# A change to a kernel

A Trainium2 kernel in raw Bass. Each change is traced through the code before it is run; then its result is given, and at the end why.

## The inputs

From the reference program:

~~~python
kernel_name = 'mk_xattn_ffn_d2_seqx_r8_28faa9'
~~~

The reference program's inputs, by name, type and shape:

~~~text
x: float32 [4, 512, 128]
ctx_1024: float32 [4, 77, 128]
mask_BxSxS2_ik0: int32 [4, 512, 77]
L0_xattn_fm_w: float32 [8, 8]
L0_xattn_fm_b: float32 [8]
L0_xattn_fc_w: float32 [128, 256]
L0_xattn_fc_b: float32 [128]
L0_ffn_gate_W: float32 [128, 8]
L0_ffn_W1: float32 [8, 128, 64]
L0_ffn_b1: float32 [8, 64]
L0_ffn_W2: float32 [8, 64, 128]
L0_ffn_b2: float32 [8, 128]
L0_ffn_Ws1: float32 [128, 64]
L0_ffn_bs1: float32 [64]
L0_ffn_Ws2: float32 [64, 128]
L0_ffn_bs2: float32 [128]
L0_ffn_route_scale: float32 []
L1_xattn_Wq: float32 [128, 128]
L1_xattn_bq: float32 [128]
L1_xattn_Wk: float32 [128, 128]
L1_xattn_bk: float32 [128]
L1_xattn_Wv: float32 [128, 128]
L1_xattn_bv: float32 [128]
L1_xattn_Wo: float32 [128, 128]
L1_xattn_bo: float32 [128]
L1_ffn_gate_w: float32 [8, 128]
L1_ffn_gate_up_w: float32 [8, 1024, 128]
L1_ffn_down_w: float32 [8, 128, 512]
~~~

## The kernel

This version passes the check below. Parts that the changes do not touch are left out, as marked.

~~~python
from contextlib import ExitStack
import concourse.bass as bass
from concourse import mybir
F32 = mybir.dt.float32
F32R = mybir.dt.float32r
BF16 = mybir.dt.bfloat16
I32 = mybir.dt.int32
ALU = mybir.AluOpType
ACT = mybir.ActivationFunctionType
AX = mybir.AxisListType
P = 128
NB, SEQ, D = 4, 512, 128
NI = SEQ // P
KEYS = 77
HEADS, HD, FD = 16, 8, 16
GH = 4
NG = HEADS // GH
GK = GH * KEYS
R = P // GH
E0, H0 = 8, 64
E1, F1 = 8, 512
NT = NB * NI
CH = 2
ROWS = NT * P
NBLK = CH * NT + E1 - 1
EPS = 1e-5
BIG = 3.0e38
SCALE = float(D) ** -0.5
UNUSED = -1.0e4
RING = 4
STEPS = NB * NG
def maxima(G, part):
    if part == 2:
        return [(NB - 1, n) for n in range(NI)] if G == 2 * NG - 1 else []
    if G < 2 * NG:
        b, n = G // NG + 1, NI * (G % NG) + 2 * part
    elif G < 3 * NG - 1:
        b, n = NB - 1, NI * (G % NG + 1) + 2 * part
    else:
        return []
    return [(b, n), (b, n + 1)]
TURN_MAX = {NG - 1: 1, 2 * NG - 1: 2, 3 * NG - 2: 3}
TURN_KEYS = {2: 1, NG: 2, 2 * NG + 1: 3}
TURN_XN = {1: 2, NG + 1: 3}
EARLY = 2
ACT_APPLY = ((3, 0), (3, 1))
GR = 32
FC_ROW = 3 * E0 + 1
BR = 3 * GR
HOT_POOL = range(18, 23)
HOT_ACT = range(23, 32)
AHEAD = 2
ACT_Y = 1
RING_D = 4
HOT_ORDER = [0, 1, 23, 2, 3, 24, 4, 5, 18, 6, 7, 25, 8, 9, 26, 10, 11, 19, 12, 27, 13, 14, 28, 20, 15, 16, 29, 17, 21, 30, 31, 22]
XR = 4
UNROLL = 8
PACK = 6
LOOP0 = 4
LOOP1 = LOOP0 + (NBLK - 1 - LOOP0) // UNROLL * UNROLL
LAST_Y = NBLK - 3
def two_layer_kernel(nc, A, out):
    with ExitStack() as ctx:
        def sem(name):
            return ctx.enter_context(nc.semaphore(name))
        def sb(name, shape, dt=F32, at=ctx):
            return at.enter_context(nc.sbuf_tensor(name, shape, dt))
        ps = ctx.enter_context(nc.psum_tensor("ps", [P, 8, 512], F32))
        bank = [ps[:, i, :] for i in range(8)]
        x = sb("x", [P, NB, NI, D])
        xn = sb("xn", [P, NB, NI, D])
        xnT = sb("xnT", [P, NB, SEQ])
        stats = sb("stats", [P, NB, NI, 6])
        mv = sb("mv", [P, NB, NI, 2])
        rstd = sb("rstd", [P, NB, NI])
        ident = sb("ident", [P, P])
        identb = sb("identb", [P, P], BF16)
        neghalf = sb("neghalf", [P, NI])
        bo = sb("bo", [P, D])
        pack1 = sb("pack1", [P, E0 * H0 + H0 + E0 + 4 * D + 4])
        W1 = pack1[:, 0:E0 * H0]
# ... lines 82 to 123 left out
        oT = sb("oT", [P, 2, SEQ], at=l0)
        ctxT = sb("ctxT", [P, NB * KEYS], at=l0)
        pack0 = sb("pack0", [P, P + 2 + GH], at=l0)
        Wz = pack0[:, 0:P]
        fmb = pack0[:, P:P + 1]
        sgn = pack0[:, P + 1:P + 2]
        maskJ = pack0[:, P + 2:P + 2 + GH]
        bz = sb("bz", [P, 1], at=l0)
        warm = sb("warm", [P, 1], at=l0)
        KT = sb("KT", [P, NB * KEYS], at=l0)
        VT = sb("VT", [P, NB * KEYS], at=l0)
        mx = sb("mx", [P, 2, NI, HEADS], at=l0)
        mT = sb("mT", [HEADS, 2, SEQ], at=l0)
        rec = sb("rec", [P, 2, NI, GH], at=l0)
        on = sb("on", [P, 2, NI, HEADS * FD], at=l0)
        onT = sb("onT", [P, NI, 2, P], at=l0)
        l0.close()
        mlp = ExitStack()
        hraw = sb("hraw", [P, 2, SEQ], at=mlp)
        hg = sb("hg", [P, 2, 4, SEQ], at=mlp)
        hs = sb("hs", [P, 2, SEQ // 2], at=mlp)
        gT3 = sb("gT3", [BR, NB, SEQ], BF16, at=mlp)
        mlp.close()
        r_hot = sb("r_hot", [P, CH * NT, P], BF16)
        dist = sb("dist", [P, RING_D, P], BF16)
        b_hot = sb("b_hot", [P, CH * NT, NBLK], BF16)
        gl = sb("gl", [P, 2, F1])
        hh = sb("hh", [P, 2, F1])
        hhT = sb("hhT", [P, 2, 4, P])
        xg = sb("xg", [P, XR, D])
        xghi = sb("xghi", [P, 2, P], F32R)
        xglo = sb("xglo", [P, 2, P], F32R)
        yb = sb("yb", [P, 2, D])
        yl = sb("yl", [P, 3, D])
        m_kq = sb("m_kq", [1, NBLK * E1])
        scm = sb("scm", [P, 2, NI])
        shift = sb("shift", [P, 2, NI])
        nmean = sb("nmean", [P, NI])
        nmr = sb("nmr", [P, 2, NB, NI])
        pr = sb("pr", [P, NB, NI, KEYS])
        prT = sb("prT", [KEYS, 2, SEQ])
        srec = sb("srec", [P, 2, NI])
        uphi = sb("uphi", [P, E1 * 2 * F1], F32R)
        dnT = sb("dnT", [P, E1 * F1])
        onehot = sb("onehot", [P, CH, NT, E1])
        wgt = sb("wgt", [P, CH, NT])
        cnt = sb("cnt", [P, NT + 1, E1], BF16)
        lower = sb("lower", [P, P], BF16)
        onesb = sb("onesb", [P, P], BF16)
        before = sb("before", [P, E1, E1])
        iota_k = sb("iota_k", [P, NBLK])
        iota_kb = sb("iota_kb", [P, NBLK], BF16)
        iota_r = sb("iota_r", [P, P], BF16)
        token = sb("token", [P, CH * NT])
        minus = sb("minus", [P, CH * NT])
        pad_row = sb("pad_row", [P, NBLK])
        m_ni = sb("m_ni", [P, 2, E1], I32)
        m_bb = sb("m_bb", [P, E1])
        m_ce = sb("m_ce", [P, E1])
        m_lt = sb("m_lt", [P, E1, E1])
        m_at = sb("m_at", [P, NT, E1])
        m_pos = sb("m_pos", [P, CH * NT])
        m_posi = sb("m_posi", [P, 3, CH * NT], I32)
        m_posf = sb("m_posf", [P, CH * NT])
        m_blk = sb("m_blk", [P, CH * NT], BF16)
        m_pe = sb("m_pe", [P, CH, NT, E1])
        m_k = m_kq[0:1, :].rearrange("p (k e) -> p k e", e=E1)
        m_kf = sb("m_kf", [1, NBLK])
        blk_e = sb("blk_e", [1, NBLK], I32)
        m_pack = sb("m_pack", [1, NBLK])
        blk_es = sb("blk_es", [1, NBLK + PACK], I32)
        used = sb("used", [1, 1], I32)
        row_i = sb("row_i", [P, 4, NBLK], I32)
        row_f = sb("row_f", [P, NBLK])
        src_row = sb("src_row", [P, NBLK], I32)
        dst_row = sb("dst_row", [P, NBLK], I32)
        yc = [xn[:, :, :, :], xnT[:, :, :].rearrange("p b (i d) -> p b i d", i=NI)]
        xn_dram = nc.dram_tensor("xn_dram", (ROWS, D), F32, kind="Internal").ap()
        y_dram = nc.dram_tensor("y_dram", (CH * ROWS + NBLK * P, D), F32, kind="Internal").ap()
        XT3 = (5, 0, 5, 0)
        def load_sem(name):
            return sem("ld_" + name)
        ld_x = [load_sem(f"x{b}") for b in range(NB)]
        ld_l0, ld_ctx, ld_w, ld_small, ld_mask = (load_sem(n) for n in ("l0", "ctx", "w", "small", "mask"))
        ld_up = [load_sem(f"up{e}") for e in range(E1)]
        ld_dn = [load_sem(f"dn{e}") for e in range(E1)]
        stored = sem("stored")
        pool_ident, pool_const, pool_moe, pool_mask, pool_pad, pool_kb = (
            sem("pool_" + n) for n in ("ident", "const", "moe", "mask", "pad", "kb"))
        pool_rstd, pool_bias = sem("pool_rstd"), sem("pool_bias")
        dve_route = sem("dve_route")
        dve_zero, pool_zero, pool_qh = sem("dve_zero"), sem("pool_zero"), sem("pool_qh")
        dve_link = sem("dve_link")
        dve_bz, pe_kz, act_kst, pe_vt, act_vx = (sem(n) for n in ("dve_bz", "pe_kz", "act_kst", "pe_vt", "act_vx"))
        pe_fold, dve_fold = sem("pe_fold"), sem("dve_fold")
        dve_mv, dve_xn, pe_xT, xT_ready = sem("dve_mv"), sem("dve_xn"), sem("pe_xT"), sem("act_xT")
        pe_z, act_qs = sem("pe_z"), sem("act_qs")
        pe_max, dve_max, pe_nmT, act_mT = (sem(n) for n in ("pe_max", "dve_max", "pe_nmT", "act_mT"))
        shifted = [[sem(f"shifted{h}{g}") for g in range(NG)] for h in range(2)]
        pe_sc, act_ex, pe_av, act_oT, pe_T, dve_on, pe_onT, act_onT, pe_fc = (
            sem(n) for n in ("pe_sc", "act_ex", "pe_av", "act_oT", "pe_T", "dve_on", "pe_onT", "act_onT", "pe_fc"))
        dve_x = sem("dve_x")
        pe_lg, act_lg, dve_g, pe_gT, dve_gT, pe_G, pe_h, act_h, dve_hg, pe_y = (
            sem(n) for n in ("pe_lg", "act_lg", "dve_g", "pe_gT", "dve_gT", "pe_G", "pe_h", "act_h", "dve_hg", "pe_y"))
        pe_s1, dve_s1, act_s1, pe_pT, act_pT, pe_o1 = (sem(n) for n in ("pe_s1", "dve_s1", "act_s1", "pe_pT", "act_pT", "pe_o1"))
        xn2_ready = [[sem(f"xn{k}{b}") for b in range(NB)] for k in (2, 3)]
        act_hi, dve_lo = sem("act_hi"), sem("dve_lo")
        dve_cnt, pe_rank, dve_hot, pe_inv, dve_idx = (sem(n) for n in ("dve_cnt", "pe_rank", "dve_hot", "pe_inv", "dve_idx"))
        pe_xg, dve_xg, pe_up, act_gl, dve_h, pe_hT, act_hT, pe_y1, dve_y1 = (
            sem(n) for n in ("pe_xg", "dve_xg", "pe_up", "act_gl", "dve_h", "pe_hT", "act_hT", "pe_y1", "dve_y1"))
        dve_posf, dve_bhot, dve_rhot, pool_rhot, act_rhot, act_dist, dve_src = (
            sem(n) for n in ("dve_posf", "dve_bhot", "dve_rhot", "pool_rhot", "act_rhot", "act_dist", "dve_src"))
        xn_stored = sem("xn_stored")
        gathered = [sem(f"gathered{r}") for r in range(XR)]
        scattered = [sem("scattered0"), sem("scattered1")]
        y_loaded = [[sem(f"y_loaded{c}{b}") for b in range(NB)] for c in range(CH)]
        act_y, act_y1, dve_y, dve_out = sem("act_y"), sem("act_y1"), sem("dve_y"), sem("dve_out")
        x_dram = A["x"].rearrange("b (p i) d -> b p i d", p=P)
        out_dram = out.rearrange("b (p i) d -> b p i d", p=P)
        mask_dram = A["mask_BxSxS2_ik0"].rearrange("b (p i) k -> b p i k", p=P)
        xn_rows = xn_dram.rearrange("(p n) d -> p n d", p=P)
        y_rows = y_dram[0:CH * ROWS, :].rearrange("(p c n) d -> p c n d", p=P, c=CH)
        def row(name):
            return A[name].rearrange("(a n) -> a n", a=1)
        def col(name):
            return A[name].rearrange("(n a) -> n a", a=1)
        def everywhere(name, n=P):
            return A[name].partition_broadcast(n)
        block = ctx.enter_context(nc.Block())
        N_SMALL = 8
        @block.sync
        def _(sp):
            sp.dma_start(x[:, 0, 0:2, :], x_dram[0][:, 0:2, :]).then_inc(ld_x[0], 16)
            sp.dma_start(x[:, 0, 2:4, :], x_dram[0][:, 2:4, :]).then_inc(ld_x[0], 16)
            sp.dma_start(pack0[:, :], A["pack0"]).then_inc(ld_l0, 16)
            sp.dma_start(ctxT[:, :], A["ctx_1024"]).then_inc(ld_ctx, 16)
            for b in range(1, NB):
# ... lines 261 to 271 left out
            def up_weights(e):
                sp.dma_start(uplo[:, 2 * F1 * e:2 * F1 * (e + 1)].bitcast(F32), A["up"][e]).then_inc(ld_up[e], 16)
# ... lines 274 to 290 left out
            sp.wait_ge(dve_hot, 1)
            filled = sp.value_load(used[0:1, 0:1], min_val=CH * NT, max_val=NBLK)
            sp.wait_ge(scattered[0], (filled + 1) // 2 * 16)
            sp.wait_ge(scattered[1], filled // 2 * 16)
            for b in range(NB):
                for c in range(CH):
                    sp.dma_start(yc[c][:, b, :, :], y_rows[:, c, b * NI:(b + 1) * NI, :]).then_inc(y_loaded[c][b], 16)
            for b in range(NB):
# ... lines 299 to 302 left out
            sp.wait_ge(stored, 16 * NB)
        def wide(ap, *shape):
            return ap.to_broadcast(list(shape))
        @block.gpsimd
        def _(g):
            link = [0]
            def ordered(ins):
                link[0] += 1
                ins.then_inc(pool_const, 1)
                g.wait_ge(pool_const, link[0])
            def band(t, pattern, mult, width, base=0):
                ordered(g.affine_select(out=t, in_=t, compare_op=ALU.is_ge, fill=0.0, base=base,
                                        pattern=pattern, channel_multiplier=mult))
                ordered(g.affine_select(out=t, in_=t, compare_op=ALU.is_ge, fill=0.0, base=width - 1 - base,
                                        pattern=[[-s, n] for s, n in pattern], channel_multiplier=-mult))
            def layernorm_rstd(k, b):
                g.wait_ge(dve_mv, k * NB + b + 1)
                ordered(g.tensor_scalar(rstd[:, b, :], mv[:, b, :, 1], EPS, None, ALU.add))
                power = g.tensor_tensor(rstd[:, b, :], rstd[:, b, :], neghalf[:, :], ALU.pow)
                if (k, b) in ACT_APPLY:
                    ordered(power)
                    ordered(g.tensor_scalar(nmean[:, :], mv[:, b, :, 0], -1.0, None, ALU.mult))
                    g.tensor_tensor(nmr[:, k - 2, b, :], nmean[:, :], rstd[:, b, :], ALU.mult).then_inc(pool_rstd, 1)
                else:
                    power.then_inc(pool_rstd, 1)
# ... lines 328 to 333 left out
            def spread_keys(b, g0, g1):
                n = g1 - g0
                g.tensor_tensor(kb[:, b, g0:g1, :].bitcast(F32R).rearrange("p g (j k) -> p g j k", j=GH),
                                wide(kst[:, g0:g1, b * KEYS:(b + 1) * KEYS].unsqueeze(2), P, n, GH, KEYS),
                                wide(maskJ[:, :].unsqueeze(1).unsqueeze(3), P, n, GH, KEYS), ALU.mult).then_inc(pool_kb, 1)
            def round_queries(b, q):
                if b >= 2:
                    g.wait_ge(pe_max, HEADS * (b - 1))
                g.wait_ge(act_qs, NG * b + q + 1)
                g.tensor_copy(qh[:, b % 2, q, :], qs[:, b, q, :]).then_inc(pool_qh, 1)
# ... lines 344 to 358 left out
            spread_keys(3, 0, NG)
            ordered(g.iota(iota8[:, :, :], pattern=[[0, NT], [-1, E0]], base=E0, channel_multiplier=0,
                           allow_small_or_imprecise_dtypes=True))
            for part in range(3):
                ordered(g.memset(selGt[:, part, :], 1.0))
                band(selGt[:, part, :], [[1, 4 * P]], -H0, H0, base=H0 * E0 * part)
            ordered(g.tensor_tensor(selGt[:, 0, :], selGt[:, 0, :], selGt[:, 1, :], ALU.add))
            ordered(g.tensor_tensor(selGt[:, 0, :], selGt[:, 0, :], selGt[:, 2, :], ALU.add))
# ... lines 367 to 386 left out
            g.memset(Vo[:, :, D:D + 1], 1.0).then_inc(pool_moe, 1)
            layernorm_rstd(1, 0)
            layernorm_rstd(1, 1)
            g.wait_ge(dve_fold, 4)
            g.tensor_tensor(maskb[:, :, :].rearrange("p b (i k) -> p b i k", i=NI),
                            maskb[:, :, :].rearrange("p b (i k) -> p b i k", i=NI),
                            wide(keyc[:, :].rearrange("p (b i k) -> p b i k", b=NB, i=1), P, NB, NI, KEYS), ALU.add)\
                .then_inc(pool_mask, 1)
            for b in range(2, NB):
                layernorm_rstd(1, b)
            def const(t, value=None, **iota):
                if value is not None:
                    ordered(g.memset(t, value))
                else:
                    ordered(g.iota(t, allow_small_or_imprecise_dtypes=True, **iota))
            const(lower[:, :], 1.0)
            ordered(g.affine_select(out=lower[:, :], in_=lower[:, :], compare_op=ALU.is_gt, fill=0.0, base=0,
                                    pattern=[[1, P]], channel_multiplier=-1))
            const(onesb[:, :], 1.0)
            const(cnt[:, NT, :], 0.0)
            const(before[:, :, :], 1.0)
            ordered(g.affine_select(out=before[:, :, :], in_=before[:, :, :], compare_op=ALU.is_gt, fill=0.0, base=0,
                                    pattern=[[1, E1], [-1, E1]], channel_multiplier=0))
            const(iota_k[:, :], pattern=[[1, NBLK]], base=0, channel_multiplier=0)
            const(iota_r[:, :], pattern=[[1, P]], base=0, channel_multiplier=0)
            const(iota_kb[:, :], pattern=[[1, NBLK]], base=0, channel_multiplier=0)
            const(token[:, 0:1], pattern=[[0, 1]], base=P, channel_multiplier=1)
            ordered(g.tensor_scalar(token[:, 0:1], token[:, 0:1], 1.0 / 64, None, ALU.mult))
            for w in (1, 2, 4, 8, 16):
                ordered(g.tensor_scalar(token[:, w:2 * w], token[:, 0:w], float(2 ** w), None, ALU.mult))
            ordered(g.tensor_scalar(minus[:, :], token[:, :], -1.0, None, ALU.mult))
            g.iota(pad_row[:, :], pattern=[[P, NBLK]], base=CH * ROWS, channel_multiplier=1,
                   allow_small_or_imprecise_dtypes=True).then_inc(pool_pad, 1)
            for b in range(NB):
                layernorm_rstd(2, b)
            for b in range(NB):
                layernorm_rstd(3, b)
            def gather(k):
                if k >= XR:
                    g.wait_ge(pe_xg, k - XR + 1)
                g.indirect_dma_start(xg[:, k % XR, :], None, xn_dram,
                                     bass.IndirectOffsetOnAxis(ap=src_row[:, k:k + 1], axis=0)).then_inc(gathered[k % XR], 16)
            def scatter(k):
                if k >= LAST_Y:
                    g.wait_ge(act_y1, k - LAST_Y + 1)
                else:
                    g.wait_ge(dve_y1, k + 1)
                g.indirect_dma_start(y_dram, bass.IndirectOffsetOnAxis(ap=dst_row[:, k:k + 1], axis=0),
                                     yl[:, k - LAST_Y, :] if k >= LAST_Y else yb[:, k % 2, :], None).then_inc(scattered[k % 2], 16)
            g.wait_ge(dve_posf, 1)
            for n in HOT_POOL:
                g.tensor_scalar(r_hot[:, n, :], iota_r[:, :], m_posf[:, n:n + 1], token[:, n:n + 1],
                                ALU.is_equal, ALU.mult).then_inc(pool_rhot, 1)
            g.wait_ge(dve_src, 1)
            g.wait_ge(xn_stored, 16 * NB)
            for k in range(NBLK):
                gather(k)
                if k == XR + 2:
                    g.wait_ge(dve_idx, 1)
                if k >= XR + 2:
                    scatter(k - XR - 2)
            for k in range(NBLK - XR - 2, NBLK):
                scatter(k)
        @block.vector
        def _(v):
            link = [0]
            routed = [0]
            def step(ins):
                if routed[0]:
                    routed[0] += 1
                    ins.then_inc(dve_route, 1)
                else:
                    link[0] += 1
                    ins.then_inc(dve_link, 1)
            def settle():
                if routed[0] > 1:
                    v.wait_ge(dve_route, routed[0] - 1)
                else:
                    v.wait_ge(dve_link, link[0])
# ... lines 466 to 475 left out
            def layernorm_apply(k, b):
                v.wait_ge(pool_rstd, k * NB + b + 1)
                for i in range(NI):
                    v.tensor_scalar(xn[:, b, i, :], x[:, b, i, :], mv[:, b, i, 0:1], rstd[:, b, i:i + 1],
                                    ALU.subtract, ALU.mult).then_inc(dve_xn if k < 2 else xn2_ready[k - 2][b], 1)
            def first_best(t0, t1, src, best, onehot_):
                t, n = slice(t0, t1), t1 - t0
                def w(i):
                    return wide(r_m[:, i, t].unsqueeze(2), P, n, E0)
                step(v.tensor_reduce(r_m[:, best, t], src[:, t, :], AX.X, ALU.max))
                settle()
# ... lines 487 to 494 left out
            def second_best(t0, t1):
                t = slice(t0, t1)
                step(v.scalar_tensor_tensor(out=r_a[:, t, :], in0=r_o1[:, t, :], scalar=-BIG, in1=r_s[:, t, :],
                                            op0=ALU.mult, op1=ALU.add))
                settle()
                first_best(t0, t1, r_a, 2, r_o2)
            def best_weights(t0, t1):
                m, t = r_m, slice(t0, t1)
                step(v.tensor_tensor(m[:, 4, t], m[:, 0, t], m[:, 2, t], ALU.add))
                settle()
                step(v.reciprocal(m[:, 5, t], m[:, 4, t]))
                settle()
                step(v.tensor_tensor(m[:, 0, t], m[:, 0, t], m[:, 5, t], ALU.mult))
                step(v.tensor_tensor(m[:, 2, t], m[:, 2, t], m[:, 5, t], ALU.mult))
                settle()
            def max_of(b, n):
                g, i = divmod(n, NI)
                v.wait_ge(pe_max, HEADS * b + n + 1)
                if n == 0 and b >= 2:
                    v.wait_ge(pe_nmT, NG + b - 2)
                v.tensor_reduce(mx[:, b % 2, i, GH * g:GH * g + GH],
                                bank[4 + n % 2][:, 0:GK].rearrange("p (j k) -> p j k", j=GH), AX.X, ALU.max).then_inc(dve_max, 1)
            def normalise(G):
# ... lines 518 to 524 left out
                v.tensor_tensor(on[:, b % 2, :, GH * FD * g:GH * FD * (g + 1)].rearrange("p i (j f) -> p i j f", j=GH),
                                o[:, :, :, 0:FD], wide(rec[:, G % 2, :, :].unsqueeze(3), P, NI, GH, FD),
                                ALU.mult).then_inc(dve_on, 1)
            def fold(n):
                v.wait_ge(pe_fold, n + 1)
                if n < 2:
                    v.tensor_scalar((KT, VT)[n][:, :], bank[4][:, 0:NB * KEYS], bqkv[:, 1 + n:2 + n], None, ALU.add).then_inc(dve_fold, 1)
                elif n < 4:
                    v.tensor_copy((keyA, keyc)[n - 2][:, :], bank[4][:, 0:NB * KEYS]).then_inc(dve_fold, 1)
                else:
                    v.wait_ge(ld_small, 16 * N_SMALL)
                    v.tensor_tensor(Vo[:, :, 0:D], bank[4][0:KEYS, :].rearrange("k (b d) -> k b d", b=NB),
                                    wide(bo[0:KEYS, :].unsqueeze(1), KEYS, NB, D), ALU.add).then_inc(dve_fold, 1)
            def gate_scores(part, t0, t1):
                t = slice(t0, t1)
                v.wait_ge(act_lg, part + 1)
                step(v.tensor_scalar(r_s[:, t, :], r_s[:, t, :], 1.0, None, ALU.add))
                settle()
                step(v.reciprocal(r_s[:, t, :], r_s[:, t, :]))
                settle()
                step(v.tensor_scalar(r_s[:, t, :], r_s[:, t, :], route_scale[:, 0:1], None, ALU.mult))
                settle()
            def gate_parts(t0, t1):
                t, n = slice(t0, t1), t1 - t0
                step(v.tensor_tensor(r_o1[:, t, :], r_o1[:, t, :], wide(r_m[:, 0, t].unsqueeze(2), P, n, E0), ALU.mult))
                step(v.tensor_tensor(r_o2[:, t, :], r_o2[:, t, :], wide(r_m[:, 2, t].unsqueeze(2), P, n, E0), ALU.mult))
                settle()
                step(v.tensor_tensor(g3r[:, t, :], r_o1[:, t, :], r_o2[:, t, :], ALU.add))
# ... lines 553 to 561 left out
                settle()
                v.tensor_copy(g3[:, t, 1:3, 0:3 * E0], wide(g3[:, t, 0:1, 0:3 * E0], P, n, 2, 3 * E0)).then_inc(dve_g, 1)
            def attention_out(b):
                v.wait_ge(pe_fc, b + 1)
                v.tensor_tensor(x[:, b, :, :].rearrange("p i d -> p (i d)"), bank[0 if b == NB - 2 else 7],
                                x[:, b, :, :].rearrange("p i d -> p (i d)"), ALU.add).then_inc(dve_x, 1)
                v.wait_ge(dve_x, b + 1)
                layernorm_stats(b)
# ... lines 570 to 611 left out
            def copy_gates(b):
                v.wait_ge(pe_gT, b + 1)
                v.tensor_copy(gT3[:, b, :], bank[7 if b >= 2 else 5].bitcast(BF16)[0:BR, 0:SEQ]).then_inc(dve_gT, 1)
            def gated(b, c):
                n = 4 * b + c
                if c == 0 and b >= 2:
                    v.wait_ge(pe_y, b - 1)
                v.wait_ge(act_h, 5 * b + c + 1)
                v.wait_ge(pe_G, n + 1)
                v.tensor_tensor(hg[:, b % 2, c, :], hraw[:, n % 2, :], bank[3 + n % 2], ALU.mult).then_inc(dve_hg, 1)
            def moe_out(b):
                v.wait_ge(pe_y, b + 1)
                xs = x[:, b, :, :].rearrange("p (a i) d -> p a (i d)", a=2)
                v.tensor_tensor(xs, ps[:, 5:7, 0:2 * D], xs, ALU.add).then_inc(dve_x, 1)
                v.wait_ge(dve_x, NB + b + 1)
                layernorm_stats(b)
            def low_weights(e):
                cols = slice(2 * F1 * e, 2 * F1 * (e + 1))
                v.wait_ge(act_hi, e + 1)
                v.tensor_tensor(uplo[:, cols], uplo[:, cols].bitcast(F32), uphi[:, cols].bitcast(F32), ALU.subtract)\
                    .then_inc(dve_lo, 1)
# ... lines 633 to 673 left out
            def softmax_shift(b):
                v.wait_ge(pe_s1, b + 1)
                if b >= 2:
                    v.wait_ge(act_s1, NI * (b - 1))
                step(v.tensor_reduce(scm[:, b % 2, :], bank[1 + b % 2][:, 0:NI * KEYS].rearrange("p (i k) -> p i k", i=NI),
                                     AX.X, ALU.max))
                settle()
                v.tensor_scalar(shift[:, b % 2, :], scm[:, b % 2, :], -BIG / 2, -SCALE, ALU.max, ALU.mult).then_inc(dve_s1, 1)
# ... lines 682 to 716 left out
            settle()
            step(v.tensor_tensor(r_a[:, :, :], lg, wide(r_m[:, 0, :].unsqueeze(2), P, NT, E1), ALU.subtract))
            settle()
            def chosen(src, onehot_):
                step(v.scalar_tensor_tensor(out=r_b[:, :, :], in0=src, scalar=0.0, in1=iota8[:, :, :],
                                            op0=ALU.is_equal, op1=ALU.mult))
                settle()
                step(v.tensor_reduce(r_m[:, 1, :], r_b[:, :, :], AX.X, ALU.max))
                settle()
                step(v.tensor_tensor(onehot_[:, :, :], r_b[:, :, :], wide(r_m[:, 1, :].unsqueeze(2), P, NT, E1), ALU.is_equal))
                settle()
            chosen(r_a[:, :, :], r_o1)
# ... lines 729 to 732 left out
            v.wait_ge(dve_g, EARLY + 2)
            step(v.tensor_tensor(r_s[:, :, :], r_a[:, :, :], wide(r_m[:, 2, :].unsqueeze(2), P, NT, E1), ALU.subtract))
            settle()
            chosen(r_s[:, :, :], r_o2)
# ... lines 737 to 739 left out
            v.wait_ge(act_lg, EARLY + 2)
            step(v.tensor_scalar(r_m[:, 4, :], r_m[:, 3, :], 1.0, None, ALU.add))
            settle()
            step(v.reciprocal(wgt[:, 0, :], r_m[:, 4, :]))
# ... lines 744 to 746 left out
            v.wait_ge(pool_pad, 1)
            v.wait_ge(pe_rank, 1)
            step(v.tensor_scalar(m_ni[:, 0, :], rank[:, NT, :], float(P - 1), None, ALU.add))
            settle()
            step(v.tensor_scalar(m_ni[:, 1, :], m_ni[:, 0, :], 7, None, ALU.logical_shift_right))
            settle()
            step(v.tensor_tensor(m_lt[:, :, :], wide(m_ni[:, 1, :].unsqueeze(1), P, E1, E1), before[:, :, :], ALU.mult))
            settle()
            step(v.tensor_reduce(m_bb[:, :], m_lt[:, :, :], AX.X, ALU.add))
            settle()
            step(v.tensor_tensor(m_ce[:, :], m_bb[:, :], m_ni[:, 1, :], ALU.add))
            step(v.scalar_tensor_tensor(out=m_at[:, :, :], in0=wide(m_bb[:, :].unsqueeze(1), P, NT, E1), scalar=float(P),
                                        in1=rank[:, 0:NT, :], op0=ALU.mult, op1=ALU.add))
            settle()
            step(v.tensor_tensor(m_pe[:, :, :, :], onehot[:, :, :, :], wide(m_at[:, :, :].unsqueeze(1), P, CH, NT, E1), ALU.mult))
            settle()
            step(v.tensor_reduce(m_pos[:, :].rearrange("p (c t) -> p c t", c=CH), m_pe[:, :, :, :], AX.X, ALU.add))
            settle()
            step(v.tensor_copy(m_posi[:, 0, :], m_pos[:, :]))
            settle()
            step(v.tensor_scalar(m_posi[:, 1, :], m_posi[:, 0, :], P - 1, None, ALU.bitwise_and))
            step(v.tensor_scalar(m_posi[:, 2, :], m_posi[:, 0, :], 7, None, ALU.logical_shift_right))
            settle()
            v.tensor_copy(m_posf[:, :], m_posi[:, 1, :]).then_inc(dve_posf, 1)
            step(v.tensor_copy(m_blk[:, :], m_posi[:, 2, :]))
            settle()
            v.tensor_tensor(b_hot[:, :, :], wide(m_blk[:, :].unsqueeze(2), P, CH * NT, NBLK),
                            wide(iota_kb[:, :].unsqueeze(1), P, CH * NT, NBLK), ALU.is_equal).then_inc(dve_bhot, 1)
            v.wait_ge(dve_posf, 1)
            for n in range(HOT_POOL[0]):
                v.tensor_scalar(r_hot[:, n, :], iota_r[:, :], m_posf[:, n:n + 1], token[:, n:n + 1],
                                ALU.is_equal, ALU.mult).then_inc(dve_rhot, 1)
            step(v.tensor_tensor(m_k[:, :, :], wide(m_ce[0:1, :].unsqueeze(1), 1, NBLK, E1),
                                 wide(iota_k[0:1, :].unsqueeze(2), 1, NBLK, E1), ALU.is_le))
            settle()
            step(v.tensor_reduce(m_kf[:, :], m_k[:, :, :], AX.X, ALU.add))
            v.wait_ge(pe_inv, 1)
            found = bank[5][:, 0:NBLK]
            bits = found.bitcast(I32)
            high, low, dhigh, dlow = (row_i[:, i, :] for i in range(4))
            step(v.tensor_scalar(high, bits, 12, (P - 1) * NT, ALU.logical_shift_right, ALU.bitwise_and))
            step(v.tensor_scalar(low, bits, 23, NT - 1, ALU.logical_shift_right, ALU.bitwise_and))
            settle()
            v.tensor_tensor(src_row[:, :], high, low, ALU.bitwise_or).then_inc(dve_src, 1)
            settle()
            step(v.tensor_scalar(m_kf[:, :], m_kf[:, :], float(E1 - 1), None, ALU.min))
            settle()
            step(v.tensor_copy(blk_e[:, :], m_kf[:, :]))
            step(v.tensor_copy(used[:, :], m_ce[0:1, E1 - 1:E1]))
            end = NBLK - PACK + 3
            body = slice(LOOP0, end)
            step(v.tensor_copy(m_pack[:, body], m_kf[:, LOOP0 - 2:end - 2]))
            for j in range(1, PACK):
                settle()
                step(v.scalar_tensor_tensor(out=m_pack[:, body], in0=m_kf[:, LOOP0 - 2 + j:end - 2 + j],
                                            scalar=float(E1 ** j), in1=m_pack[:, body], op0=ALU.mult, op1=ALU.add))
            settle()
            v.tensor_copy(blk_es[:, body], m_pack[:, body]).then_inc(dve_hot, 1)
            step(v.tensor_scalar(dhigh, bits, 11, (P - 1) * CH * NT, ALU.logical_shift_right, ALU.bitwise_and))
            step(v.tensor_scalar(dlow, bits, 23, CH * NT - 1, ALU.logical_shift_right, ALU.bitwise_and))
            step(v.scalar_tensor_tensor(out=row_f[:, :], in0=found, scalar=0.0, in1=pad_row[:, :], op0=ALU.is_equal, op1=ALU.mult))
            settle()
# ... lines 809 to 811 left out
            def split_xg(k, s):
                v.wait_ge(pe_xg, k + 1)
                v.tensor_copy(xghi[:, s, :], bank[7][:, 0:P]).then_inc(dve_xg, 1)
                v.wait_ge(dve_xg, 2 * k + 1)
                v.tensor_tensor(xglo[:, s, :], bank[7][:, 0:P], xghi[:, s, :].bitcast(F32), ALU.subtract).then_inc(dve_xg, 1)
            def gate_up(k, s, first=False):
                v.wait_ge(act_gl, k + 1)
                if not first:
                    v.wait_ge(pe_hT, k - 1)
                v.tensor_tensor(hh[:, s, :], gl[:, s, :], bank[2 + s], ALU.mult).then_inc(dve_h, 1)
            def copy_y(k, s, first=False):
                v.wait_ge(pe_y1, k + 1)
                if not first:
                    v.wait_ge(scattered[s], 8 * k - 8 * s)
                v.tensor_copy(yb[:, s, :], bank[6][:, 0:D]).then_inc(dve_y1, 1)
            def block_step(k, s, first=False):
                split_xg(k + 1, 1 - s)
                copy_y(k - 2, s, first)
                gate_up(k, s)
# ... lines 831 to 842 left out
            def first_rows(b):
                v.wait_ge(y_loaded[0][b], 16)
                for i in range(NI):
                    v.scalar_tensor_tensor(out=x[:, b, i, :], in0=yc[0][:, b, i, :], scalar=wgt[:, 0, b * NI + i:b * NI + i + 1],
                                           in1=x[:, b, i, :], op0=ALU.mult, op1=ALU.add).then_inc(dve_y, 1)
# ... lines 848 to 866 left out
        def _(s):
            def copy_xT(k, b, src):
                s.wait_ge(pe_xT, k * NB + b + 1)
                s.activation(xnT[:, b, :], src, ACT.Copy).then_inc(xT_ready, 1)
            s.wait_ge(ld_l0, 16)
            s.activation(warm[:, 0:1], fmb, ACT.Exp)
            s.wait_ge(dve_bz, 1)
            s.wait_ge(pe_kz, 1)
            def keys(g):
                s.activation(kst[:, g, 0:NB * KEYS], bank[3 + g][:, 0:NB * KEYS], ACT.Exp, bias=bz[:, 0:1], scale=sgn)\
                    .then_inc(act_kst, 1)
            def copy_vx(b):
                s.wait_ge(pe_vt, b + 1)
                s.activation(Vx[0:KEYS, b, :], bank[6 if b == 0 else 7][0:KEYS, :], ACT.Copy).then_inc(act_vx, 1)
            def queries(b, g0, n):
                s.wait_ge(pe_z, b + 1)
                s.activation(qs[:, b, g0:g0 + n, :], ps[:, g0:g0 + n, :], ACT.Exp, bias=bz[:, 0:1], scale=sgn).then_inc(act_qs, n)
            def copy_mT0(g):
                s.wait_ge(pe_nmT, g + 1)
                if g >= 2:
                    s.wait_ge(shifted[0][g - 2], 16)
                s.activation(mT[0:GH, g % 2, :], bank[7][0:GH, :], ACT.Copy, scale=-1.0).then_inc(act_mT, 1)
            def copy_mT(b):
                s.wait_ge(pe_nmT, NG + b)
                if b <= 2:
                    s.wait_ge(shifted[0][NG - 1 if b == 1 else NG - 2], 16)
                s.activation(mT[:, b % 2, :], bank[4][0:HEADS, :], ACT.Copy, scale=-1.0).then_inc(act_mT, 1)
            def copy_oT(G):
                s.wait_ge(pe_av, G + 1)
                if G >= 2:
                    s.wait_ge(pe_T, G - 1)
                s.activation(oT[:, G % 2, :], bank[6], ACT.Copy).then_inc(act_oT, 1)
            def copy_onT(b, pair):
                s.wait_ge(pe_onT, b * NI + 2 * pair + 2)
                s.activation(onT[:, 2 * pair:2 * pair + 2, :, :].rearrange("p i a t -> p (i a t)"),
                             bank[7], ACT.Copy).then_inc(act_onT, 2)
            for g in range(NG - 1):
                keys(g)
# ... lines 905 to 916 left out
            def gate_exp(part, t0, t1):
                s.wait_ge(pe_lg, part + 1)
                s.activation(r_s[:, t0:t1, :],
                             bank[5 if part < EARLY else 0][:, t0 * E0:t1 * E0].rearrange("p (i e) -> p i e", i=t1 - t0),
                             ACT.Exp, scale=-1.0).then_inc(act_lg, 1)
            for G in range(STEPS):
                b, g = divmod(G, NG)
# ... lines 924 to 929 left out
                if G < STEPS:
                    for h in range(2):
# ... lines 932 to 935 left out
                        if p >= RING:
                            s.wait_ge(pe_av, (p - RING) // 2 + 1)
                        s.activation(ex[0:KEYS, p % RING, :, :], ps[0:KEYS, 2 * h:2 * h + 2, :], ACT.Exp, scale=SCALE).then_inc(act_ex, 1)
                if G < 2:
                    copy_mT0(2 + G)
# ... lines 941 to 959 left out
            def high_weights(e):
                cols = slice(2 * F1 * e, 2 * F1 * (e + 1))
                s.wait_ge(ld_up[e], 16)
                s.activation(uphi[:, cols], uplo[:, cols].bitcast(F32), ACT.Copy).then_inc(act_hi, 1)
            def gelu0(b, c):
                n = 5 * b + c
# ... lines 966 to 989 left out
            def softmax_exp(b):
                s.wait_ge(dve_s1, b + 1)
                for i in range(NI):
                    s.activation(pr[:, b, i, :], bank[1 + b % 2][:, i * KEYS:(i + 1) * KEYS], ACT.Exp,
                                 bias=shift[:, b % 2, i:i + 1], scale=SCALE).then_inc(act_s1, 1)
            def normalised(k, b):
                s.wait_ge(pool_rstd, k * NB + b + 1)
                for i in range(NI):
                    s.activation(xn[:, b, i, :], x[:, b, i, :], ACT.Identity, bias=nmr[:, k - 2, b, i:i + 1],
                                 scale=rstd[:, b, i:i + 1]).then_inc(xn2_ready[k - 2][b], 1)
            def copy_probs(b):
                s.wait_ge(pe_pT, b + 1)
                if b >= 2:
                    s.wait_ge(pe_o1, b - 1)
                s.activation(prT[:, b % 2, :], bank[3][0:KEYS, :], ACT.Copy).then_inc(act_pT, 1)
            copy_xT(2, 0, bank[0])
            high_weights(6)
# ... lines 1007 to 1015 left out
            copy_probs(2)
            softmax_exp(3)
            copy_probs(3)
            normalised(3, 0)
            normalised(3, 1)
            copy_xT(3, 0, bank[XT3[0]])
            copy_xT(3, 1, bank[XT3[1]])
            copy_xT(3, 2, bank[XT3[2]])
            copy_xT(3, 3, bank[XT3[3]])
            s.wait_ge(dve_g, EARLY + 2)
            s.activation(r_m[:, 3, :], r_m[:, 2, :], ACT.Exp).then_inc(act_lg, 1)
            def distance(i):
                n = HOT_ACT[i]
                if i >= RING_D:
                    s.wait_ge(act_rhot, i - RING_D + 1)
                s.activation(dist[:, i % RING_D, :], iota_r[:, :], ACT.Square, bias=m_posf[:, n:n + 1], scale=-1.0).then_inc(act_dist, 1)
            def hot_rows(i):
                n = HOT_ACT[i]
                s.wait_ge(act_dist, i + 1)
                s.activation(r_hot[:, n, :], dist[:, i % RING_D, :], ACT.Relu, bias=token[:, n:n + 1], scale=minus[:, n:n + 1])\
                    .then_inc(act_rhot, 1)
            s.wait_ge(pool_pad, 1)
            s.wait_ge(dve_posf, 1)
            for i in range(len(HOT_ACT) + AHEAD):
                if i < len(HOT_ACT):
                    distance(i)
                if i >= AHEAD:
                    hot_rows(i - AHEAD)
            def gelu(k, s_, first=False):
                s.wait_ge(pe_up, k + 1)
                if not first:
                    s.wait_ge(dve_h, k - 1)
                s.activation(gl[:, s_, :], bank[s_], ACT.Gelu).then_inc(act_gl, 1)
            def copy_hT(k, s_, first=False):
                s.wait_ge(pe_hT, k + 1)
                if not first:
                    s.wait_ge(pe_y1, k - 1)
                s.activation(hhT[:, s_, :, :].rearrange("p c t -> p (c t)"), bank[4], ACT.Copy).then_inc(act_hT, 1)
            gelu(0, 0, first=True)
            for k in range(1, LOOP0):
                gelu(k, k % 2, first=k < 2)
                copy_hT(k - 1, (k - 1) % 2, first=k < 3)
            with s.Fori(LOOP0, LOOP1, UNROLL) as k0:
                for j in range(UNROLL):
                    gelu(k0 + j, j % 2)
                    copy_hT(k0 + j - 1, 1 - j % 2)
            def last_y(k):
                s.wait_ge(pe_y1, k + 1)
                s.activation(yl[:, k - LAST_Y, :], bank[6][:, 0:D], ACT.Copy).then_inc(act_y1, 1)
            for k in range(LOOP1, NBLK):
                gelu(k, k % 2)
                copy_hT(k - 1, (k - 1) % 2)
            last_y(LAST_Y)
# ... lines 1069 to 1072 left out
            for b in range(ACT_Y, NB):
                s.wait_ge(y_loaded[1][b], 16)
                for i in range(NI):
                    s.activation(yc[1][:, b, i, :], yc[1][:, b, i, :], ACT.Copy,
                                 scale=wgt[:, 1, b * NI + i:b * NI + i + 1]).then_inc(act_y, 1)
        @block.tensor
        def _(pe):
            def mm(out_, lhsT, rhs, start=True, stop=True):
                return pe.matmul(out_, lhsT, rhs, start=start, stop=stop, skip_group_check=True)
            def transpose_xn(k, b, dst):
                for i in range(NI):
                    if k < 2:
                        pe.wait_ge(dve_xn, (k * NB + b) * NI + i + 1)
                    else:
                        pe.wait_ge(xn2_ready[k - 2][b], i + 1)
                    ins = pe.transpose(dst[:, i * P:(i + 1) * P], xn[:, b, i, :], ident[:, :])
                ins.then_inc(pe_xT, 1)
            def spread(src, cols, n, bank0):
                for g in range(NG):
                    ins = mm(bank[bank0 + g][:, 0:n], Wz[R * g:R * g + R, :], src[R * g:R * g + R, cols])
                return ins
            def turn_keys(b, dst):
                for g in range(NG):
                    ins = pe.transpose(dst[0:KEYS, g * P:(g + 1) * P], kst[:, g, b * KEYS:(b + 1) * KEYS], ident[:, :])
                ins.then_inc(pe_vt, 1)
            def queries(b):
                pe.wait_ge(xT_ready, b + 1)
                if b == 1:
                    pe.wait_ge(act_qs, NG)
                elif b >= 2:
                    pe.wait_ge(act_ex, 2 * (NG * (b - 2) + 3))
                spread(xnT[:, b, :], slice(0, SEQ), SEQ, 0).then_inc(pe_z, 1)
            def fill(n, to=7):
                for _ in range(n):
                    mm(bank[to], identb[:, :], wide(identb[:, :].unsqueeze(1), P, 4, P))
            def max_job(b, n):
                g, i = divmod(n, NI)
# ... lines 1110 to 1121 left out
            def turn_max0(g):
                pe.wait_ge(dve_max, NI * (g + 1))
                if g >= 1:
                    pe.wait_ge(act_mT, g)
                for i in range(NI):
                    ins = pe.transpose(bank[7][0:GH, i * P:(i + 1) * P], mx[:, 0, i, GH * g:GH * g + GH], ident[:, :])
                ins.then_inc(pe_nmT, 1)
            def turn_max(b):
                pe.wait_ge(dve_max, HEADS * (b + 1))
                for i in range(NI):
                    ins = pe.transpose(bank[4][0:HEADS, i * P:(i + 1) * P], mx[:, b % 2, i, :], ident[:, :])
                ins.then_inc(pe_nmT, 1)
# ... lines 1134 to 1176 left out
            def turn_on(b, pair, dst):
                for i in range(2):
                    for a in range(2):
                        at = (2 * i + a) * P
                        ins = pe.transpose(dst[:, at:at + P], on[:, b % 2, 2 * pair + i, a * P:(a + 1) * P], ident[:, :])
                ins.then_inc(pe_onT, 2)
            def project(b, dst):
                pe.wait_ge(ld_w, 16)
                pe.wait_ge(pool_bias, 1)
                pe.wait_ge(act_onT, (b + 1) * NI)
                for i in range(NI):
                    for a in range(2):
                        mm(dst[:, i * D:(i + 1) * D], onT[:, i, a, :], fcT[:, a, :], a == 0, False)
                    ins = mm(dst[:, i * D:(i + 1) * D], wide(onecol[:, 0:1], BR, P), b2s[:, :], False, True)
                ins.then_inc(pe_fc, 1)
            def gate_logits(b, last, dst):
                pe.wait_ge(ld_small, 16 * N_SMALL)
                pe.wait_ge(xT_ready, NB + b + 1)
                for i in range(NI):
                    at = (b * NI + i) * E0
                    ins = mm(dst[:, at:at + E0], xnT[:, b, i * P:(i + 1) * P], gate0)
                if last:
                    ins.then_inc(pe_lg, 1)
            def fold(n):
# ... lines 1201 to 1209 left out
                elif n == 3:
                    ins = mm(bank[4][:, 0:NB * KEYS], wide(bqkv[:, 0:1], P, P), KT[:, :])
                else:
                    for b in range(NB):
# ... lines 1214 to 1406 left out
            def mask1(b):
                pe.wait_ge(pool_mask, 1)
                if b < 2:
                    pe.wait_ge(act_h, 5 * NB)
                else:
                    pe.wait_ge(act_s1, NI * (b - 1))
                mm(bank[1 + b % 2][:, 0:NI * KEYS], ident[:, :], maskb[:, b, :], True, False)
            def scores1(b):
                pe.wait_ge(xT_ready, 2 * NB + b + 1)
                for i in range(NI):
                    o = bank[1 + b % 2][:, i * KEYS:(i + 1) * KEYS]
                    ins = mm(o, xnT[:, b, i * P:(i + 1) * P], keyA[:, b * KEYS:(b + 1) * KEYS], False, True)
                ins.then_inc(pe_s1, 1)
            def turn_xn2(b):
                pe.wait_ge(xT_ready, 2 * NB + b)
                transpose_xn(2, b, bank[0])
# ... lines 1423 to 1440 left out
            def turn_xn3(b):
                if b >= 2:
                    pe.wait_ge(xT_ready, 3 * NB + b - 1)
                transpose_xn(3, b, bank[XT3[b]])
            def expert_logits(b):
                pe.wait_ge(xT_ready, 3 * NB + b + 1)
                for i in range(NI):
                    at = (b * NI + i) * E1
                    ins = mm(bank[4][:, at:at + E1], xnT[:, b, i * P:(i + 1) * P], gate1)
                if b == NB - 1:
                    ins.then_inc(pe_lg, 1)
# ... lines 1452 to 1477 left out
            turn_xn3(1)
            expert_logits(0)
            fill(2, to=3)
            turn_xn3(2)
            expert_logits(1)
            turn_xn3(3)
            expert_logits(2)
            expert_logits(3)
            fill(3, to=3)
            pe.wait_ge(dve_x, 3 * NB)
            pe.wait_ge(pool_pad, 1)
            for n in range(2, 10, 2):
                pe.wait_ge(dve_route, n)
                fill(2, to=3)
            pe.wait_ge(dve_cnt, 1)
            rank = bank[6][:, 0:(NT + 1) * E1]
            mm(rank, lower[:, :], cnt[:, :, :].rearrange("p t e -> p (t e)"), True, False)
            for t in range(NT):
                left = NT - t
                ins = mm(rank[:, (t + 1) * E1:].rearrange("p (t e) -> p t e", e=E1), onesb[:, :],
                         wide(cnt[:, t:t + 1, :], P, left, E1), False, t == NT - 1)
            ins.then_inc(pe_rank, 1)
            for n in range(17, 27, 2):
                pe.wait_ge(dve_route, n)
                fill(2, to=3)
            fill(3, to=3)
            pe.wait_ge(dve_bhot, 1)
            for n in HOT_ORDER:
                if n in HOT_ACT:
                    pe.wait_ge(act_rhot, n - HOT_ACT[0] + 1)
                elif n in HOT_POOL:
                    pe.wait_ge(pool_rhot, n - HOT_POOL[0] + 1)
                else:
                    pe.wait_ge(dve_rhot, n + 1)
                ins = mm(bank[5][:, 0:NBLK], r_hot[:, n, :], b_hot[:, n, :], n == HOT_ORDER[0], n == HOT_ORDER[-1])
                if n in HOT_ORDER[3:-4:4]:
                    fill(1, to=3)
            ins.then_inc(pe_inv, 1)
            fill(3, to=3)
            pe.wait_ge(dve_src, 1)
            fill(9, to=3)
            def turn_xg(k, r, first=False):
                pe.wait_ge(gathered[r], (k - r) * (16 // XR) + 16)
                if not first:
                    pe.wait_ge(dve_xg, 2 * k)
                pe.transpose(bank[7][:, 0:P], xg[:, r, :], ident[:, :]).then_inc(pe_xg, 1)
            def experts(k):
                packed = pe.value_load(blk_es[0:1, bass.ds(k, 1)], min_val=0, max_val=E1 ** PACK - 1)
                return [((packed // E1 ** j) % E1) * F1 for j in range(PACK)]
            def up(k, s, e, first=False):
                pe.wait_ge(dve_xg, 2 * k + 2)
                if not first:
                    pe.wait_ge(dve_h, k - 1)
                for a in range(2):
                    o = bank[2 * a + s]
                    cols = bass.ds(e * 2 + a * F1, F1)
                    mm(o, xghi[:, s, :], uphi[:, cols], True, False)
                    mm(o, xghi[:, s, :], uplo[:, cols], False, False)
                    ins = mm(o, xglo[:, s, :], uphi[:, cols], False, True)
                ins.then_inc(pe_up, 1)
            def turn_h(k, s, first=False):
                pe.wait_ge(dve_h, k + 1)
                if not first:
                    pe.wait_ge(act_hT, k)
                for c in range(4):
                    ins = pe.transpose(bank[4][:, c * P:(c + 1) * P], hh[:, s, c * P:(c + 1) * P], ident[:, :])
                ins.then_inc(pe_hT, 1)
# ... lines 1545 to 1553 left out
            def block_step(k, j, e, e2, first=False):
                s = j % 2
                up(k, s, e)
                turn_xg(k + 1, (j + 1) % XR)
                down(k - 2, s, e2, first)
                turn_h(k - 1, 1 - s)
# ... lines 1560 to 1599 left out
_INS = ["x", "ctx_1024", "mask_BxSxS2_ik0", "L0_ffn_Ws2", "L0_ffn_bs1", "L0_ffn_route_scale", "L1_xattn_bo"]
def _packed(a):
# ... lines 1602 to 1619 left out
    pack2 = _np.concatenate([
        a["L1_xattn_Wq"], a["L1_xattn_Wk"].T, a["L1_xattn_Wv"].T, a["L1_xattn_Wo"].T,
        a["L0_xattn_fc_w"].T.reshape(2, P, D).transpose(1, 0, 2).reshape(P, 2 * D), a["L1_ffn_gate_w"].T,
        a["L1_xattn_bq"][:, None], a["L1_xattn_bk"][:, None], a["L1_xattn_bv"][:, None]], axis=1)
    pack3 = _np.zeros((3, GR, D), _np.float32)
    for t in range(3):
# ... lines 1626 to 1631 left out
def kernel(**inputs):
# ... lines 1633 to 1642 left out
    for name, a in laid.items():
# ... lines 1644 to 1647 left out
        aps[name] = nc.dram_tensor(f"in_{name}_dram", a.shape, _mybir.dt.from_np(a.dtype), kind="ExternalInput").ap()
    out = nc.dram_tensor("out_0_dram", (NB, SEQ, D), F32, kind="ExternalOutput").ap()
# ... lines 1650 to 1653 left out
~~~

## The check

Each version is built for the chip and then run in the instruction-level simulator with its race detector on. The run must end, and the outputs must be finite and agree with the reference within bounds. A version can fail by a data race, a semaphore race, a deadlock, NaN or inf, wrong values, a read of memory that it has not written, or a refusal by the build. The simulator fills memory that was never written with NaN and refuses most reads of bytes that still belong to an earlier tile.

## Change 1, to the kernel above

~~~diff
--- before.py
+++ after.py
@@ -47,12 +47,12 @@
 GR = 32
 FC_ROW = 3 * E0 + 1
 BR = 3 * GR
-HOT_POOL = range(18, 23)
-HOT_ACT = range(23, 32)
+HOT_POOL = range(21, 27)
+HOT_ACT = range(27, 32)
 AHEAD = 2
 ACT_Y = 1
 RING_D = 4
-HOT_ORDER = [0, 1, 23, 2, 3, 24, 4, 5, 18, 6, 7, 25, 8, 9, 26, 10, 11, 19, 12, 27, 13, 14, 28, 20, 15, 16, 29, 17, 21, 30, 31, 22]
+HOT_ORDER = [0, 1, 2, 3, 4, 5, 6, 7, 8, 21, 22, 27, 23, 9, 10, 28, 11, 12, 24, 13, 14, 29, 15, 25, 16, 17, 30, 18, 26, 19, 31, 20]
 XR = 4
 UNROLL = 8
 PACK = 6
@@ -147,6 +147,8 @@
         r_hot = sb("r_hot", [P, CH * NT, P], BF16)
         dist = sb("dist", [P, RING_D, P], BF16)
         b_hot = sb("b_hot", [P, CH * NT, NBLK], BF16)
+        b_one = sb("b_one", [P, CH * NT, NBLK], BF16)
+        pcol = sb("pcol", [P, 1])
         gl = sb("gl", [P, 2, F1])
         hh = sb("hh", [P, 2, F1])
         hhT = sb("hhT", [P, 2, 4, P])
@@ -231,6 +233,7 @@
         dve_cnt, pe_rank, dve_hot, pe_inv, dve_idx = (sem(n) for n in ("dve_cnt", "pe_rank", "dve_hot", "pe_inv", "dve_idx"))
         pe_xg, dve_xg, pe_up, act_gl, dve_h, pe_hT, act_hT, pe_y1, dve_y1 = (
             sem(n) for n in ("pe_xg", "dve_xg", "pe_up", "act_gl", "dve_h", "pe_hT", "act_hT", "pe_y1", "dve_y1"))
+        act_bhot = sem("act_bhot")
         dve_posf, dve_bhot, dve_rhot, pool_rhot, act_rhot, act_dist, dve_src = (
             sem(n) for n in ("dve_posf", "dve_bhot", "dve_rhot", "pool_rhot", "act_rhot", "act_dist", "dve_src"))
         xn_stored = sem("xn_stored")
@@ -410,8 +413,8 @@
             const(iota_k[:, :], pattern=[[1, NBLK]], base=0, channel_multiplier=0)
             const(iota_r[:, :], pattern=[[1, P]], base=0, channel_multiplier=0)
             const(iota_kb[:, :], pattern=[[1, NBLK]], base=0, channel_multiplier=0)
-            const(token[:, 0:1], pattern=[[0, 1]], base=P, channel_multiplier=1)
-            ordered(g.tensor_scalar(token[:, 0:1], token[:, 0:1], 1.0 / 64, None, ALU.mult))
+            const(pcol[:, :], pattern=[[0, 1]], base=P, channel_multiplier=1)
+            const(token[:, 0:1], 1.0 / 64)
             for w in (1, 2, 4, 8, 16):
                 ordered(g.tensor_scalar(token[:, w:2 * w], token[:, 0:w], float(2 ** w), None, ALU.mult))
             ordered(g.tensor_scalar(minus[:, :], token[:, :], -1.0, None, ALU.mult))
@@ -435,7 +438,7 @@
                                      yl[:, k - LAST_Y, :] if k >= LAST_Y else yb[:, k % 2, :], None).then_inc(scattered[k % 2], 16)
             g.wait_ge(dve_posf, 1)
             for n in HOT_POOL:
-                g.tensor_scalar(r_hot[:, n, :], iota_r[:, :], m_posf[:, n:n + 1], token[:, n:n + 1],
+                g.tensor_scalar(r_hot[:, n, :], iota_r[:, :], m_posf[:, n:n + 1], 2.0 ** n / 64,
                                 ALU.is_equal, ALU.mult).then_inc(pool_rhot, 1)
             g.wait_ge(dve_src, 1)
             g.wait_ge(xn_stored, 16 * NB)
@@ -770,11 +773,11 @@
             v.tensor_copy(m_posf[:, :], m_posi[:, 1, :]).then_inc(dve_posf, 1)
             step(v.tensor_copy(m_blk[:, :], m_posi[:, 2, :]))
             settle()
-            v.tensor_tensor(b_hot[:, :, :], wide(m_blk[:, :].unsqueeze(2), P, CH * NT, NBLK),
+            v.tensor_tensor(b_one[:, :, :], wide(m_blk[:, :].unsqueeze(2), P, CH * NT, NBLK),
                             wide(iota_kb[:, :].unsqueeze(1), P, CH * NT, NBLK), ALU.is_equal).then_inc(dve_bhot, 1)
             v.wait_ge(dve_posf, 1)
             for n in range(HOT_POOL[0]):
-                v.tensor_scalar(r_hot[:, n, :], iota_r[:, :], m_posf[:, n:n + 1], token[:, n:n + 1],
+                v.tensor_scalar(r_hot[:, n, :], iota_r[:, :], m_posf[:, n:n + 1], 2.0 ** n / 64,
                                 ALU.is_equal, ALU.mult).then_inc(dve_rhot, 1)
             step(v.tensor_tensor(m_k[:, :, :], wide(m_ce[0:1, :].unsqueeze(1), 1, NBLK, E1),
                                  wide(iota_k[0:1, :].unsqueeze(2), 1, NBLK, E1), ALU.is_le))
@@ -1039,6 +1042,9 @@
             for i in range(len(HOT_ACT) + AHEAD):
                 if i < len(HOT_ACT):
                     distance(i)
+                if i == AHEAD + 1:
+                    s.wait_ge(dve_bhot, 1)
+                    s.activation(b_hot[:, :, :], b_one[:, :, :], ACT.Copy, scale=pcol[:, 0:1]).then_inc(act_bhot, 1)
                 if i >= AHEAD:
                     hot_rows(i - AHEAD)
             def gelu(k, s_, first=False):
@@ -1501,7 +1507,7 @@
                 pe.wait_ge(dve_route, n)
                 fill(2, to=3)
             fill(3, to=3)
-            pe.wait_ge(dve_bhot, 1)
+            pe.wait_ge(act_bhot, 1)
             for n in HOT_ORDER:
                 if n in HOT_ACT:
                     pe.wait_ge(act_rhot, n - HOT_ACT[0] + 1)
@@ -1510,7 +1516,7 @@
                 else:
                     pe.wait_ge(dve_rhot, n + 1)
                 ins = mm(bank[5][:, 0:NBLK], r_hot[:, n, :], b_hot[:, n, :], n == HOT_ORDER[0], n == HOT_ORDER[-1])
-                if n in HOT_ORDER[3:-4:4]:
+                if n in HOT_ORDER[15:-8:4]:
                     fill(1, to=3)
             ins.then_inc(pe_inv, 1)
             fill(3, to=3)
~~~

### Trace

1. The diff, in order.
 - `HOT_POOL`, `HOT_ACT` and `HOT_ORDER`: DVE 0..20, Pool 21..26, ACT 27..31.
 - SBUF: new `b_one` [P, 32, 39] BF16 and `pcol` [P, 1] F32, placed between `b_hot` and `gl`.
 - New semaphore `act_bhot`.
 - Pool constants: `pcol` gets 128+p, and `token[:, 0:1]` becomes 1/64.
 - Pool and DVE `r_hot`: the second scalar becomes the immediate `2.0 ** n / 64`.
 - DVE's `is_equal` now writes `b_one`.
 - ACT at i == AHEAD + 1 writes `b_hot` = `b_one` * `pcol`.
 - PE waits on `act_bhot`, and the `fill` slice becomes [15:-8:4].

2. Is `HOT_ORDER` complete and monotone per engine? DVE entries run 0..8, 9, 10, 11, 12, 13, 14, 15, 16, 17, 18, 19, 20, which is 21. Pool entries run 21, 22, 23, 24, 25, 26. ACT entries run 27, 28, 29, 30, 31. The total is 32. The PE waits are `dve_rhot` 1..21, `pool_rhot` 1..6 and `act_rhot` 1..5, and each producer makes that many increments. `range(HOT_POOL[0])` gives 21 trips. First is 0 and last is 20, so start and stop each occur once. The fills fall at indices 15, 19 and 23 and write bank 3, not bank 5. No fault here.

3. Is the encoded number the same? Before, r_hot carried (128+p)·2^n/64 and b_hot carried 1. Now r_hot carries 2^n/64 and b_hot carries 128+p. Integers 128..255 need 8 significant bits and a power of two needs one, so both are exact in BF16 and the product is unchanged. On ACT, Relu(dist·(−t) + t) gives t at distance 0 and 0 at distance 1 or more, with t = 2^n/64. `token` doubles from column 0, so column n is 2^n/64. The arithmetic holds, provided `pcol` still contains 128+p when ACT reads it.

4. Does ACT block? With 5 entries and AHEAD 2, i runs 0..6. At i = 2, `distance(2)` and `hot_rows(0)` run. At i = 3, `distance(3)`, the wait on `dve_bhot`, the copy and `hot_rows(1)` run. At i = 4, `distance(4)` needs `act_rhot` ≥ 1, given at i = 2. At i = 6, `hot_rows(4)` needs `act_dist` 5, given at i = 4. DVE issues `dve_bhot` after its own steps and `m_blk`, with no wait on ACT between `dve_posf` and it. PE waits `act_bhot` 1, incremented by the copy itself. There is no cycle.

5. Are the new operands legal and written? `b_one` is written by DVE before `dve_bhot`, and ACT waits for that. The scale `pcol[:, 0:1]` is a [P, 1] SBUF operand, a form that the Trainium skill's ScalarE page allows. The `pcol` iota goes through `const`, thus `ordered`, and Pool waits for its completion before the `pad_row` iota that raises `pool_pad`. ACT waits `pool_pad` 1. Two ordered instructions replace two, so the `pool_const` count is kept. By name, the first write precedes the read.

6. Which bytes does `pcol` occupy? `mlp` is opened after `l0.close()` and closed just before `r_hot`, so `hraw`, `hg`, `hs` and `gT3` start at the same base as `r_hot`. Offsets in bytes per partition:
 - mlp: `hraw` 0..4096, `hg` 4096..20480, `hs` to 22528, `gT3` to 26624.
 - After it: `r_hot` 0..8192, `dist` to 9216, `b_hot` to 11712, `b_one` to 14208, `pcol` at 14208.
 `pcol` therefore lies inside `hg`. 14208 − 4096 = 10112 = 8192 + 1920, which is `hg[:, 1, 0, 480]`. Padding of small tensors does not change this, since all the sizes before it are multiples of 32.

7. Is that harmless, as it is for its neighbours? `r_hot`, `dist`, `b_hot` and `b_one` are written only once routing has reached `dve_posf`, long after the first FFN. The other Pool constants (`lower`, `cnt`, `iota_k`, `token` and so on) come after `uphi` and `dnT`. Without the new names `m_kq` already ends at 31904, so they are beyond 26624. `pcol` alone is a Pool constant inside the mlp range.

8. When does Pool write `pcol`? The last external waits before it are `g.wait_ge(dve_fold, 4)` and, in `layernorm_rstd(1, 3)`, `g.wait_ge(dve_mv, 8)`. That value is reached by the layer-norm statistics after `attention_out(3)`. Pool's next external wait is `dve_mv` 9 in `layernorm_rstd(2, 0)`, after all the constants. So the iota runs while the first FFN is computing.

9. Who uses `hg[:, 1, 0, :]` then? `gated(1, 0)` and `gated(3, 0)` write it on DVE, since b % 2 = 1:
 `v.tensor_tensor(hg[:, b % 2, c, :], hraw[:, n % 2, :], bank[3 + n % 2], ALU.mult).then_inc(dve_hg, 1)`.
 Their waits are `pe_y`, `act_h` and `pe_G`. The PE reads are left out, but the printed DVE writes suffice. Batch 3 of the FFN needs the normalised x of batch 3, hence `pool_rstd` 8, which Pool raises before the constants. That increment does not cover the later `pcol` iota. Conversely, Pool waits for no `dve_hg` or `pe_y`. `pool_pad`, which would cover it, is awaited only in routing.

10. Could `pool_rstd` 9 order them? It follows `pcol`, but its first consumer needs `moe_out(0)` statistics. At most it could put `gated(3, 0)` after the iota. The wait at c == 0 there is only `pe_y` ≥ 2. Then `gated(3, 0)` would overwrite `pcol` with an activation, and every `b_hot` partition would be scaled wrongly. It does nothing for `gated(1, 0)`, whose batch must be consumed for `pe_y` 2; no increment from that work reaches Pool before the iota. Different engines are ordered only by semaphores, so the Pool write and the DVE write of the same four bytes are unordered.

11. Does the 2.5 KiB shift of later tensors add something? They move upward, away from mlp. How they meet l0's tensors and the `dnT` loads turns on lines left out, so nothing is concluded.

12. Weighing. Order, exponent encoding and semaphores are sound. The fault is the placement of `pcol`: a constant written by Pool during the first FFN in bytes that `hg` still uses. The unordered pair arises in the FFN, before any damaged index could reach an output, so the race detector should report first. Wrong row indices would be the later consequence. The forecast is a data race between the `pcol` iota and the accesses to `hg`.

Verdict before the run: it fails with a data race (chance of passing: 5 in 100).

### Result

The version failed with a data race.

~~~text
RaceCondition: Single-core race (core 0)
WRITE(pcol) without proper synchronization with prior op WRITE(hg) which is DVE instruction #262, but this WRITE is only synchronized with DVE instructions through #256.
Prior Instruction I-1174 : DVE TensorTensor wait:S[pe_G]>=5 out=[dt.float32@hg_set+2048:[[4096, 128], [1, 512]]] in=[dt.float32@hraw_set:[[1024, 128], [1, 512]], dt.float32@ps_set+1536:[[4096, 128], [1, 512]]] op=AluOpType.mult  update:S[dve_hg]++1
Current Instruction I-331 :  PL Iota wait:S[pool_const]>=47 out=[dt.float32@pcol_set:[[1, 128], [1, 1]]] pattern=[[0, 1]] base=128 channel_multiplier=1  update:S[pool_const]++1
~~~

## Trying a fix

Steps 6 to 9 found this. The prior write at `hg_set+2048`, waiting `pe_G` >= 5, is `gated(1, 0)`, DVE #262. The `pcol` iota I-331 is synchronized only through DVE #256. `pcol` needs bytes outside mlp; last in the list restores every older offset too.

~~~diff
--- before.py
+++ after.py
@@ -148,6 +148,4 @@
         dist = sb("dist", [P, RING_D, P], BF16)
         b_hot = sb("b_hot", [P, CH * NT, NBLK], BF16)
-        b_one = sb("b_one", [P, CH * NT, NBLK], BF16)
-        pcol = sb("pcol", [P, 1])
         gl = sb("gl", [P, 2, F1])
         hh = sb("hh", [P, 2, F1])
@@ -200,4 +198,6 @@
         src_row = sb("src_row", [P, NBLK], I32)
         dst_row = sb("dst_row", [P, NBLK], I32)
+        b_one = sb("b_one", [P, CH * NT, NBLK], BF16)
+        pcol = sb("pcol", [P, 1])
         yc = [xn[:, :, :, :], xnT[:, :, :].rearrange("p b (i d) -> p b i d", i=NI)]
         xn_dram = nc.dram_tensor("xn_dram", (ROWS, D), F32, kind="Internal").ap()
~~~

`pcol` now lies beyond `m_kq`, hence beyond byte 26624 and all mlp tensors. If it meets bytes of l0, the iota still follows `dve_mv` 8, after `attention_out(3)`, and `b_one` is written later still. All older tensors regain their passing offsets, and the space total is essentially unchanged. A second fault in the moved scaling or the mixed scalar operands could have been hidden, but steps 2 to 5 hold. Chance of passing: 90 in 100.

The patched version passed the check.

The pass confirms the cure by placement: with `pcol` past the mlp tensors, the unordered pair is gone, and the change's arithmetic holds in the simulator (the patched version was not run on a chip). No wait is added and no part of the change is given up. Moving `b_one` was not tested alone. That `dve_mv` 8 follows `attention_out(3)` rests on `layernorm_stats`, whose body is left out.

## Why change 1 failed

Engines are ordered only by semaphores, and tensors that share bytes need such an order whatever their names. The rule comes from the Trainium skill's architecture page. Before the change none of the printed Pool constants declared after the mlp scope lay below byte 26624: the factor 128+p was carried in `token`, as (128+p)·2^n/64 in column n, beyond `uphi` and `dnT`.

A chip can be harmed too (not run): if the iota lands before the last `hg` write over it, ACT scales `b_hot` by an activation; if it lands between an `hg` write and its read, it corrupts an activation.

The trace in hindsight. The forecast before the first run was right. Steps 6 to 9 decided it, and their offsets recount: mlp ends at 26624, `b_hot` at 11712, `pcol` starts at 14208, and `m_kq` ends at 31904 without the new names.

Step 8 leans on `layernorm_stats`, whose body is left out; the message's limit on Pool's order with DVE bears it out. Step 10's account of `gated(3, 0)` stays likely, since the message names only the write of `gated(1, 0)`. Step 11 left the upward shift open. The patched version removes that shift along with the overlap, so its pass does not say whether the shift alone would have done harm.

To carry over. When a change adds an SBUF tensor after a closed `ExitStack` scope, compute its byte offset against the closed scope's tensors. Where they overlap, check that each engine's first write to it is ordered by semaphores or an explicit drain, directly or through other engines, after the last use of the shared bytes. A constant built early needs this most, even when the tensors declared beside it are written late.
